# Rescheduling of the W2/Wo weight splitting, the MLP layer-norm scaling, the b2 bias adds and the head moves in a two-layer cross-attention megakernel

A Trainium2 kernel in raw Bass, reviewed for correctness before it was run.

## The reference

~~~python
import numpy as np
import jax
import jax.numpy as jnp
def _softmax(x, axis=-1):
    return jax.nn.softmax(x, axis=axis)
def _gelu(x):
    return jax.nn.gelu(x, approximate=True)
def _silu(x):
    return jax.nn.silu(x)
def _sigmoid(x):
    return jax.nn.sigmoid(x)
def _layernorm(x, axis=-1, eps=1e-05):
    m = jnp.mean(x, axis=axis, keepdims=True)
    v = jnp.var(x, axis=axis, keepdims=True)
    return (x - m) / jnp.sqrt(v + eps)
def _scatter_add(tgt, idx, src, axis=0):
    return tgt.at[idx].add(src)
def _segment_sum(src, seg, n):
    return jax.ops.segment_sum(src, seg, n)
kernel_name = 'mk_xattn_seq_d2_seqx_r2_ca45b9'
def setup_inputs(seed: int=0):
    np.random.seed(seed)
    _w = jnp.asarray
    def _rec_inputs():
        import jax
        import jax.numpy as jnp
        _rk = jax.random.key(seed)
        x = 7.22e-05 + 1 * jax.random.normal(jax.random.fold_in(_rk, 1), (8, 512, 512), jnp.float32)
        _lenS = 512 - jax.random.randint(jax.random.fold_in(_rk, 7), (8,), 0, max(1, 512 // 4) + 1, jnp.int32)
        _lenS2 = 512 - jax.random.randint(jax.random.fold_in(_rk, 8), (8,), 0, max(1, 512 // 4) + 1, jnp.int32)
        _ctx_1024P = jax.random.normal(jax.random.fold_in(_rk, 11), (8, 16, 512), jnp.float32)
        _ctx_1024c = jax.random.dirichlet(jax.random.fold_in(_rk, 511), 0.3 * jnp.ones((16,), jnp.float32), (8, 512))
        _ctx_1024t = jnp.einsum('bsk,bkd->bsd', _ctx_1024c, _ctx_1024P)
        _ctx_1024t = _ctx_1024t * jax.lax.rsqrt(jnp.mean(jnp.square(_ctx_1024t)) + 1e-12) * 0.953939
        ctx_1024 = 4.13588e-05 + 0.999923 * (_ctx_1024t + 0.3 * jax.random.normal(jax.random.fold_in(_rk, 611), (8, 512, 512), jnp.float32))
        return (x, ctx_1024)
    x, ctx_1024 = _rec_inputs()
    def _L0_xattn_setup():
        import jax, jax.numpy as jnp
        import numpy as np
        NH = 16
        key = jax.random.key(seed)
        ks = jax.random.split(key, 5)
        B, N, D = (4, 1024, 512)
        return {'tgt': jax.random.normal(ks[0], (B, N, D), dtype=jnp.float32), 'memory': jax.random.normal(ks[1], (B, N, D), dtype=jnp.float32), 'Wq': jax.random.normal(ks[2], (D, D), dtype=jnp.float32) * (1.0 / np.sqrt(D)), 'Wk': jax.random.normal(ks[3], (D, D), dtype=jnp.float32) * (1.0 / np.sqrt(D)), 'Wv': jax.random.normal(ks[4], (D, D), dtype=jnp.float32) * (1.0 / np.sqrt(D))}
    _L0_xattn_all = _L0_xattn_setup()
    _L0_xattn_in = {k: v for k, v in _L0_xattn_all.items() if k in ('Wq', 'Wk', 'Wv')}
    del _L0_xattn_all
    def _L1_xattn_setup():
        import jax, jax.numpy as jnp
        import numpy as np
        DIM = 512
        HEADS = 16
        HEAD_DIM = DIM // HEADS
        HIDDEN = int(DIM * 4.0)
        SCALE = HEAD_DIM ** (-0.5)
        EPS = 1e-05
        def layer_norm(x, g, b):
            mu = jnp.mean(x, axis=-1, keepdims=True)
            var = jnp.var(x, axis=-1, keepdims=True)
            return (x - mu) * jax.lax.rsqrt(var + EPS) * g + b
        key = jax.random.key(seed)
        ks = jax.random.split(key, 16)
        s = 0.02
        return {'x': jax.random.normal(ks[0], (4, 512, DIM), dtype=jnp.float32), 'y': jax.random.normal(ks[1], (4, 1024, DIM), dtype=jnp.float32), 'gq': jnp.ones((DIM,), jnp.float32), 'bq': jnp.zeros((DIM,), jnp.float32), 'gkv': jnp.ones((DIM,), jnp.float32), 'bkv': jnp.zeros((DIM,), jnp.float32), 'Wq': jax.random.normal(ks[2], (DIM, DIM), jnp.float32) * s, 'Wkv': jax.random.normal(ks[3], (DIM, 2 * DIM), jnp.float32) * s, 'Wproj': jax.random.normal(ks[4], (DIM, DIM), jnp.float32) * s, 'bproj': jnp.zeros((DIM,), jnp.float32), 'gm': jnp.ones((DIM,), jnp.float32), 'bm': jnp.zeros((DIM,), jnp.float32), 'W1': jax.random.normal(ks[5], (DIM, HIDDEN), jnp.float32) * s, 'b1': jnp.zeros((HIDDEN,), jnp.float32), 'W2': jax.random.normal(ks[6], (HIDDEN, DIM), jnp.float32) * s, 'b2': jnp.zeros((DIM,), jnp.float32)}
    _L1_xattn_all = _L1_xattn_setup()
    _L1_xattn_in = {k: v for k, v in _L1_xattn_all.items() if k in ('gq', 'bq', 'gkv', 'bkv', 'Wq', 'Wkv', 'Wproj', 'bproj', 'gm', 'bm', 'W1', 'b1', 'W2', 'b2')}
    del _L1_xattn_all
    return {'x': x, 'ctx_1024': ctx_1024, 'L0_xattn_Wq': _L0_xattn_in['Wq'], 'L0_xattn_Wk': _L0_xattn_in['Wk'], 'L0_xattn_Wv': _L0_xattn_in['Wv'], 'L1_xattn_gq': _L1_xattn_in['gq'], 'L1_xattn_bq': _L1_xattn_in['bq'], 'L1_xattn_gkv': _L1_xattn_in['gkv'], 'L1_xattn_bkv': _L1_xattn_in['bkv'], 'L1_xattn_Wq': _L1_xattn_in['Wq'], 'L1_xattn_Wkv': _L1_xattn_in['Wkv'], 'L1_xattn_Wproj': _L1_xattn_in['Wproj'], 'L1_xattn_bproj': _L1_xattn_in['bproj'], 'L1_xattn_gm': _L1_xattn_in['gm'], 'L1_xattn_bm': _L1_xattn_in['bm'], 'L1_xattn_W1': _L1_xattn_in['W1'], 'L1_xattn_b1': _L1_xattn_in['b1'], 'L1_xattn_W2': _L1_xattn_in['W2'], 'L1_xattn_b2': _L1_xattn_in['b2']}
def reference(x, ctx_1024, L0_xattn_Wq, L0_xattn_Wk, L0_xattn_Wv, L1_xattn_gq, L1_xattn_bq, L1_xattn_gkv, L1_xattn_bkv, L1_xattn_Wq, L1_xattn_Wkv, L1_xattn_Wproj, L1_xattn_bproj, L1_xattn_gm, L1_xattn_bm, L1_xattn_W1, L1_xattn_b1, L1_xattn_W2, L1_xattn_b2):
    import jax
    import jax.numpy as jnp
    def _L0_xattn_ref(tgt, memory, Wq, Wk, Wv):
        import jax, jax.numpy as jnp
        import numpy as np
        NH = 16
        B, N, D = tgt.shape
        dk = D // NH
        scale = 1.0 / np.sqrt(dk)
        q = (tgt @ Wq.T).reshape(B, N, NH, dk).transpose(0, 2, 1, 3)
        k = (memory @ Wk.T).reshape(B, N, NH, dk).transpose(0, 2, 1, 3)
        v = (memory @ Wv.T).reshape(B, N, NH, dk).transpose(0, 2, 1, 3)
        scores = jnp.einsum('bhqd,bhkd->bhqk', q, k) * scale
        probs = jax.nn.softmax(scores, axis=-1)
        att = jnp.einsum('bhqk,bhkd->bhqd', probs, v)
        att = att.transpose(0, 2, 1, 3).reshape(B, N, D)
        tgt2 = att[0]
        return tgt + tgt2
    def _L1_xattn_ref(x, y, gq, bq, gkv, bkv, Wq, Wkv, Wproj, bproj, gm, bm, W1, b1, W2, b2):
        import jax, jax.numpy as jnp
        import numpy as np
        DIM = 512
        HEADS = 16
        HEAD_DIM = DIM // HEADS
        HIDDEN = int(DIM * 4.0)
        SCALE = HEAD_DIM ** (-0.5)
        EPS = 1e-05
        def layer_norm(x, g, b):
            mu = jnp.mean(x, axis=-1, keepdims=True)
            var = jnp.var(x, axis=-1, keepdims=True)
            return (x - mu) * jax.lax.rsqrt(var + EPS) * g + b
        B, M, C = x.shape
        N = y.shape[1]
        xq = layer_norm(x, gq, bq)
        ykv = layer_norm(y, gkv, bkv)
        q = (xq @ Wq).reshape(B, M, HEADS, HEAD_DIM).transpose(0, 2, 1, 3)
        kv = (ykv @ Wkv).reshape(B, N, 2, HEADS, HEAD_DIM).transpose(2, 0, 3, 1, 4)
        k, v = (kv[0], kv[1])
        attn = jax.nn.softmax(jnp.einsum('bhmd,bhnd->bhmn', q, k) * SCALE, axis=-1)
        o = jnp.einsum('bhmn,bhnd->bhmd', attn, v).transpose(0, 2, 1, 3).reshape(B, M, C)
        x = x + o @ Wproj + bproj
        h = layer_norm(x, gm, bm)
        h = jax.nn.gelu(h @ W1 + b1, approximate=False)
        x = x + h @ W2 + b2
        return x
    x = _L0_xattn_ref(x, ctx_1024, L0_xattn_Wq, L0_xattn_Wk, L0_xattn_Wv)
    x = _L1_xattn_ref(x, ctx_1024, L1_xattn_gq, L1_xattn_bq, L1_xattn_gkv, L1_xattn_bkv, L1_xattn_Wq, L1_xattn_Wkv, L1_xattn_Wproj, L1_xattn_bproj, L1_xattn_gm, L1_xattn_bm, L1_xattn_W1, L1_xattn_b1, L1_xattn_W2, L1_xattn_b2)
    return x
_drawn_inputs = setup_inputs
def setup_inputs(seed=0):
    import zlib
    import numpy as np
    out = dict(_drawn_inputs(seed))
    spreads = {'L1_xattn_gq': (1.0, 0.6),
     'L1_xattn_bq': (0.0, 0.8),
     'L1_xattn_gkv': (1.0, 0.6),
     'L1_xattn_bkv': (0.0, 0.463),
     'L1_xattn_bproj': (0.0, 0.1),
     'L1_xattn_gm': (1.0, 0.2),
     'L1_xattn_bm': (0.0, 0.371),
     'L1_xattn_b1': (0.0, 0.1),
     'L1_xattn_b2': (0.0, 0.1)}
    factors = {'L1_xattn_Wq': 8.0}
    for name, (base, spread) in spreads.items():
        noise = np.random.default_rng([zlib.crc32(name.encode()), seed]).standard_normal(out[name].shape)
        drawn = base * np.exp(spread * noise) if base else spread * noise
        out[name] = jnp.asarray(drawn.astype(out[name].dtype))
    for name, factor in factors.items():
        out[name] = (out[name] * factor).astype(out[name].dtype)
    return out
~~~

## The kernel before

This version passed the check below.

Parts that the change does not touch are left out, as marked.

~~~python
import numpy as np
import concourse.bass as bass
from concourse import mybir
F32 = mybir.dt.float32
F32R = mybir.dt.float32r
ACT = mybir.ActivationFunctionType
ALU = mybir.AluOpType
AX = mybir.AxisListType
P = 128
T = 512
D = 512
F = 2048
B = 8
NH = 16
DK = D // NH
FC = D // P
TC = T // P
HC = F // P
G = P // DK
SCALE = float(DK) ** -0.5
EPS = 1e-5
KQ = 3 * DK
KM = KQ + 1
VW = 2 * DK + 1
CH = NH * TC
NP = B + 1
STACK_DMAS = 4
PLACE_DMAS = 2
ROW_DMAS = TC
NCOLS = 6 * FC + HC
GQ, BQ, GKV, BKV, GM, BM = range(6)
SHIFT = 7
WEIGH = 9
POOL_CHUNKS = (0, 2)
STACK_AHEAD = 5
PRE = 6
COST = {"a": 2.0, "tg": 2.0, "ht": 2.0}
def parts_of(kind):
    return 1 if kind in COST else 4
class Plan:
# ... lines 41 to 76 left out
    def build(self):
# ... lines 78 to 116 left out
        def second(n, group):
            return [("y2", n, 4 * group + t) for t in range(TC)]
        def hidden(n, group):
            return [("hid", n, 4 * group + c) for c in range(4)]
        def burst(tick, n, group, units):
# ... lines 122 to 125 left out
        for n in range(2, NP + 1):
# ... lines 127 to 130 left out
            if tail:
# ... lines 132 to 147 left out
                spread([drain + 9], hidden(new, 2), front=True)
                by_chunk(drain + 9, new, 2)
                spread([drain + 10], second(new, 1), front=True)
                spread([drain + 11], hidden(new, 3), front=True)
                by_chunk(drain + 11, new, 3)
                spread([drain + 12], second(new, 2), front=True)
                spread([drain + 13], second(new, 3), front=True)
                self.ticks = drain + 15
                continue
            if old:
                burst(at + 5, old, 2, second(old, 1)[:2])
                spread(range(at + 6, at + 15), second(old, 1)[2:] + hidden(old, 3)[:3])
                spread(range(at + 15, at + 22), outs)
                spread(range(at + 22, at + 24), hidden(old, 3)[3:])
                burst(at + 24, old, 3, second(old, 2)[:2])
                rest = second(old, 2)[2:]
                spread(range(at + 25, at + 40), rest[:1] + turns[:2] + rest[1:] + turns[2:] + hidden(new, 0))
                burst(at + 40, new, 0, second(old, 3)[:2])
                spread(range(at + 41, at + 55), second(old, 3)[2:] + hidden(new, 1))
            else:
                spread(range(at + 15, at + 22), outs)
                spread(range(at + 22, at + 35), queries[-6:])
                spread(range(at + 35, at + 44), turns + hidden(new, 0))
                burst(at + 44, new, 0, [])
                spread(range(at + 45, at + 55), hidden(new, 1))
            burst(at + 55, new, 1, second(new, 0)[:2])
            spread(range(at + 56, at + CH + 5), second(new, 0)[2:] + hidden(new, 2))
    def end(self, *u):
        return self.ends[u][0]
PLAN = Plan()
NO = PLAN.no
TICKS = PLAN.ticks
def listed(pairs):
    out = {}
    for t, x in pairs:
        out.setdefault(t, []).append(x)
    return out
EVACUATED = {}
# ... lines 186 to 188 left out
NORMS = [("y", b) for b in range(B)] + [("x", b) for b in range(B)] + [("h", n) for n in range(1, NP)]
NORM_NO = {u: i for i, u in enumerate(NORMS)}
KQ_NO = {u: i for i, u in enumerate(u for u in PLAN.units if u[0] in ("k", "q"))}
V_NO = {u: i for i, u in enumerate(u for u in PLAN.units if u[0] == "v")}
GELUS = sorted([*PLAN.bursts.items(), *PLAN.by_chunk.items()])
GELU_NO = {u: i for i, u in enumerate(u for t, us in GELUS for u in us)}
G_HALVES = listed([(t + (1 + c if t < PLAN.base[NP] else 0), (n, group, c))
                   for t, us in GELUS for n, group in us for c in range(4)])
STAGED = [("y", b) for b in range(B)] + [("x", b) for b in range(1, B)]
STAGE_NO = {u: i for i, u in enumerate(STAGED)}
def transposed(kind, b):
    return ("a", 2 + b if kind == "y" else 10 + b, FC - 1)
def ready(*u):
    return NO[u] + 1
def emptied(*u):
    t, p = PLAN.ends[u]
    return t + (p == 2)
def norm_ticks(kind, i):
    if kind == "y" or i and kind == "x":
        at = PLAN.end("a", (2 if kind == "y" else 10) + i, 0) - 6
        if i == 0:
            at = PRE + 1
        elif (kind, i) == ("x", 1):
            at = PLAN.gap + 3
        return (at, at, at + 1, at + 1), at + 2, (at + 3, at + 3, at + 4, at + 4)
    if kind == "x":
        at = PLAN.gap + 2
        return (at,) * 4, at, (at + 1,) * 4
    at = tuple(emptied("out", i, t) for t in range(TC))
    return at, at[-1], (at[-1] + 1,) * 4
def norm_tables():
    stats, deviations, scales = [], [], []
    for u in NORMS:
        a, b, c = norm_ticks(*u)
        stats += [(at, (*u, t)) for t, at in enumerate(a)]
        deviations.append((b, u))
        scales += [(at, (*u, t)) for t, at in enumerate(c)]
    return listed(stats), listed(deviations), listed(scales)
STATS, DEVIATIONS, SCALES = norm_tables()
def group_tick(n, g):
    return PLAN.tick_of_pv[n * CH + (g + 1) * G * TC - 1]
def is_last_group(n, g):
    return g == G - 1 and n in (0, NP - 1)
INVERTS, JOINS = [], []
for _n in range(NP):
    for _g in range(G):
        _at = group_tick(_n, _g)
# ... lines 236 to 243 left out
            JOINS += [(_at + 3 + s + (s > 0), (_n, _g, s)) for s in range(4)]
INVERTS, JOINS = listed(INVERTS), listed(JOINS)
WHOLE = ["wk", "wv", "wq"]
WHOLE_LOAD = {"wk": 0, "wv": PRE + 3, "wq": PRE + 11}
WHOLE_HI = listed([(PRE + 1, "wk"), (PRE + 5, "wv"), (PRE + 14, "wq")])
WHOLE_LO = listed([(PRE + 1 + c // 2, ("wk", c)) for c in range(FC)] + [(PRE + 5 + c // 2, ("wv", c))
                  for c in range(FC)] + [(PRE + 14 + c // 2, ("wq", c)) for c in range(FC)])
PIECES = 16
def piece_tick(i):
    return PRE + 19 + 5 * i if i < PIECES // 2 else PLAN.base[1] + 4 + 5 * (i - PIECES // 2)
PIECE_SPLIT = listed([(piece_tick(i), i) for i in range(PIECES)])
X_SUMS = listed([(norm_ticks("x", b)[0][0] - (4 if b > 2 else 3) + t if b > 1 else PLAN.gap + 3, (b, t)) for b in range(1, B) for t in range(TC)])
RES_SUMS = listed([(PLAN.base[n + 1] + (4 if n == 1 else 3) + t, (n, t)) for n in range(1, NP) for t in range(TC)])
BIAS_AT = PLAN.base[2] + 2
WO_AT = PLAN.base[1] + 48
B2_SUMS = listed([(norm_ticks("h", n)[2][0] + 1, n) for n in range(1, NP)])
def sync_tables():
    heads, rows, places, values, stores, stage, res, outs = ([] for _ in range(8))
    for h in range(NP * NH):
        at = PLAN.tick_of_s[h * TC]
        n, g = h // NH, h % NH // G
        stored = max(PLAN.end("k", n, g), PLAN.end("q", n, g)) + 1
        heads.append((max(at - STACK_AHEAD, stored), h))
        rows.append((at + TC, h))
        at = PLAN.tick_of_pv[h * TC + TC - 1]
        places.append((at + (4 if h % G == 0 else 1), h))
    for n in range(NP):
        for g in range(G):
            at = PLAN.tick_of_pv[n * CH + g * G * TC] - 12
# ... lines 273 to 284 left out
SHARED_FROM = PLAN.base[1] + 2
HEADS, ROWS, PLACES, VALUES, STORES, STAGE_LOADS, RES_LOADS, OUT_STORES = sync_tables()
# ... lines 287 to 311 left out
W_LOADS, LATE_W_LOADS = weight_tables()
# ... lines 313 to 317 left out
def xattn_program(nc, x, ctx, l0wq, l0wk, l0wv, wq, wk, wv, wo, w1, w2, cols, bproj, b2, ident, out):
    def scratch(name, shape):
        return nc.dram_tensor(name, shape, F32, kind="Internal").ap()
# ... lines 321 to 325 left out
    place = [-(-nc.sbuf_base // 64) * 64]
    def sb(name, shape, dt, at=None):
        size = 4 * int(np.prod(shape[1:]))
        if at is None:
# ... lines 330 to 382 left out
    assert place[0] <= nc.sbuf_usable_end, (place[0], nc.sbuf_usable_end)
    xres = [xres_a, xres_b]
    l0wk_s = sb("l0wk_s", [P, 2, FC, D], F32R, at=wo_at)
    l0wv_s = sb("l0wv_s", [P, 2, FC, D], F32R, at=oT_at)
    l0wq_s = sb("l0wq_s", [P, 2, FC, D], F32R, at=hT_at)
    wq_s = sb("wq_s", [P, 2, FC, D], F32R, at=hT_at)
    wk_s = sb("wk_s", [P, 2, FC, D], F32R, at=w1_at)
    wv_s = sb("wv_s", [P, 2, FC, D], F32R, at=h_at + 4 * 2 * TC * D)
    l0wk_raw = sb("l0wk_raw", [P, FC, D], F32, at=tgt2_at)
    l0wq_raw = sb("l0wq_raw", [P, FC, D], F32, at=p_at)
    l0wv_raw = sb("l0wv_raw", [P, FC, D], F32, at=p_at + 4 * TC * T)
    whole_raw = sb("whole_raw", [P, FC, D], F32, at=tgt2_at)
    w1_raw = sb("w1_raw", [P, 2, 2, D], F32, at=tgt2_at)
    w2_raw = sb("w2_raw", [P, 2, 2, D], F32, at=ht_at)
    piece_out = sb("piece_out", [P, 2, 2, 2 * D], F32R, at=wo_at)
    o_l0 = sb("o_l0", [P, G, T], F32, at=oT_at)
    kq_out = sb("kq_out", [P, 2, 2, T], F32R, at=xres_at)
    v_out = sb("v_out", [P, 2, NH, VW], F32R, at=xres_b_at)
    xt0 = sb("xt0", [P, TC, D], F32, at=ht_at)
    wo_raw = sb("wo_raw", [P, FC, D], F32, at=ht_at)
    aT = sb("aT", [P, 2, 2, FC, T], F32R, at=g_at)
    stage = sb("stage", [P, 2, TC, D], F32, at=h_at)
    def col(k, c):
        return col_s[:, FC * k + c:FC * k + c + 1]
    ps_s = nc.alloc_psum_tensor("ps_s", [P, 2, T], F32)
    ps_t = nc.alloc_psum_tensor("ps_t", [P, 2, T], F32)
    ps_o = nc.alloc_psum_tensor("ps_o", [P, T], F32)
    ps_d = nc.alloc_psum_tensor("ps_d", [P, 3, T], F32)
# ... lines 411 to 491 left out
    block = block_cm.__enter__()
    def load_values(queue, n, g):
        i = n * G + g
        if i >= 2:
            queue.wait_ge(pv_done, (i - 1) * G * TC)
        if g == 0:
            for c in range(TC):
                j = V_NO["v", n, c]
                queue.wait_ge(v_stored[j % 2], 16 * (j // 2 + 1))
        queue.dma_start(v_s[:, i % 2].rearrange("p c h e -> p c (h e)").bitcast(F32),
                     vd[n, g]).then_inc(v_loaded[i % 2], 16)
    def store(queue, kind, n, i):
        queue.wait_ge(evacuated, ready(kind, n, i))
        if kind == "v":
            j = V_NO[kind, n, i]
# ... lines 507 to 509 left out
        else:
            j = KQ_NO[kind, n, i]
            queue.dma_start((kd if kind == "k" else qd)[n, i * P:i * P + P],
                         kq_out[:, j % 2].bitcast(F32)).then_inc(kq_stored[j % 2], 16)
    def load_stage(queue, kind, b):
        i = STAGE_NO[kind, b]
        if i >= 2:
            queue.wait_ge(unit_ready, ready(*transposed(*STAGED[i - 2])))
        queue.dma_start(stage[:, i % 2], staged_src(kind, b)).then_inc(stage_loaded[i % 2], 16)
    def load_piece(queue, i):
        if i < 2:
            queue.wait_ge(whole_split, len(WHOLE))
        elif i in (PIECES // 2, PIECES // 2 + 1):
            queue.wait_ge(unit_ready, ready("a", 10, FC - 1))
        else:
            queue.wait_ge(piece_split, i - 1)
        src = w1 if i < PIECES // 2 else w2
        c = 2 * (i % (PIECES // 2))
        queue.dma_start((w1_raw if i < PIECES // 2 else w2_raw)[:, i % 2], src[c:c + 2].rearrange("c p e -> p c e"))\
            .then_inc(piece_loaded[i % 2], 16)
    def store_piece(queue, i):
        queue.wait_ge(piece_split, i + 1)
        dst = w1d if i < PIECES // 2 else w2d
        c = 2 * (i % (PIECES // 2))
        queue.dma_start(dst[c:c + 2].rearrange("c p e -> p c e"), piece_out[:, i % 2].bitcast(F32))\
            .then_inc(piece_stored[i % 2], 16)
    def load_residual(queue, n, t):
        if t == 0:
            if n >= 3:
                queue.wait_ge(out_stored[n % 2], 16 * TC * ((n - 1) // 2))
            elif n == 1:
                for s in range(2):
                    queue.wait_ge(v_stored[s], 16 * (NP * TC // 2))
            else:
                for s in range(2):
                    queue.wait_ge(kq_stored[s], 16 * (NP * G))
        queue.dma_start(xres[n % 2][:, t], rows(x, n - 1)[:, t]).then_inc(res_loaded[n % 2], 16)
    def store_out(queue, n, t):
        queue.wait_ge(evacuated, ready("y2", n, 12 + t))
        queue.dma_start(rows(out, n - 1)[:, t], xres[n % 2][:, t]).then_inc(out_stored[n % 2], 16)
    def load_wo(queue):
        queue.wait_ge(piece_split, PIECES)
        queue.dma_start(wo_raw[:], wo).then_inc(wo_loaded, 16)
    @block.sync
    def _(sp):
        def load_stack(h):
            n, g, k = h // NH, h % NH // G, h % G
            own = slice(h % NH * DK, h % NH * DK + DK)
            if h >= G:
                sp.wait_ge(t_ready, (h - G) * TC + TC)
            if k == 0:
                for u in (("k", n, g), ("q", n, g)):
                    i = KQ_NO[u]
                    sp.wait_ge(kq_stored[i % 2], 16 * (i // 2 + 1))
            k_hi = kd[n, own, 0].unsqueeze(1).broadcast_to([DK, 2, T])
            for dst, src in ((q_st[0:2 * DK, k], qd[n, own]), (k_st[0:2 * DK, k], k_hi),
                             (q_st[2 * DK:KQ, k], qd[n, own, 0]), (k_st[2 * DK:KQ, k], kd[n, own, 1])):
# ... lines 567 to 572 left out
        def place_head(h):
            j, done = h % G, h // G
            q = slice(j * DK, j * DK + DK)
            sp.wait_ge(o_moved, h + 1)
            if done:
                sp.wait_ge(o_joined, done)
            if h == 0:
                sp.wait_ge(consts_set, 4)
            sp.dma_start(o_ab[q], o_raw[0:2 * DK, h % 2]).then_inc(o_placed[j], 16)
            sp.dma_start(rs[q.start:q.start + 1], o_raw[2 * DK:VW, h % 2]).then_inc(o_placed[j], 16)
        def load_whole(name):
            i = WHOLE.index(name)
# ... lines 585 to 589 left out
        def load_weight(kind, j):
            sp.wait_ge(unit_ready, ready(*freed_by(kind, j)))
            c = j % HC
            if kind == "w1":
# ... lines 594 to 605 left out
        sp.dma_start(bp_s[:], bproj.partition_broadcast(P)).then_inc(const_loaded, 16)
        sp.dma_start(b2_s[:], b2.partition_broadcast(P)).then_inc(const_loaded, 16)
        for tick in range(TICKS):
            for h in ROWS.get(tick, []):
# ... lines 610 to 621 left out
            for n, t in OUT_STORES.get(tick, []):
                if n == NP - 1:
                    store_out(sp, n, t)
            for kind, b in STAGE_LOADS.get(tick, []) if early else ():
                load_stage(sp, kind, b)
            if tick == PRE:
                load_stage(sp, "y", 1)
            for name, at in WHOLE_LOAD.items():
                if tick == at:
                    load_whole(name)
            for i in range(PIECES // 2):
                if tick == piece_tick(i) - 3:
                    load_piece(sp, i)
                if tick == piece_tick(i) + 2:
                    store_piece(sp, i)
        last = NP - 1
        sp.wait_ge(out_stored[last % 2], 16 * TC * (last // 2))
        sp.wait_ge(out_stored[(last - 1) % 2], 16 * TC * (last // 2))
    @block.tensor
    def _(pe):
        def transposes(u, src):
            for t in range(TC):
                ins = nc.tensor.transpose(bank(u)[:, t * P:t * P + P], src(t), id_s[:])
            ins.then_inc(unit_ready, 1)
        def part(kind, n, c, i):
            u = (kind, n, c)
            if i == 0 and NO[u] >= 3:
                pe.wait_ge(evacuated, NO[u] - 2)
            if kind == "a":
# ... lines 651 to 654 left out
                if c == 0:
# ... lines 656 to 659 left out
                    else:
                        pe.wait_ge(normed, NORM_NO["y" if n < 10 else "x", (n - 2) % B] + 1)
                transposes(u, lambda t: src[:, t, c * P:c * P + P])
                return
# ... lines 664 to 667 left out
            if kind == "ht":
                if c == 0:
                    pe.wait_ge(normed, NORM_NO["h", n] + 1)
                transposes(u, lambda t: ht[:, t, c * P:c * P + P])
                return
            if kind in ("k", "q", "v"):
                act = (1 if kind == "q" else 0) if n == 0 else (9 if kind == "q" else 1) + n
                if c == 0:
                    pe.wait_ge(evacuated, ready("a", act, i))
                src = aT[:, act % 2]
                if n == 0:
# ... lines 679 to 695 left out
            elif kind == "hid":
# ... lines 697 to 699 left out
                if c == 0:
                    pe.wait_ge(evacuated, ready("ht", n, i))
                lhs, rhs = [w1_r[:, j % W1_RING, i, a] for a in range(2)], [hT[:, b, i] for b in range(2)]
            else:
# ... lines 704 to 706 left out
                if t == 0:
                    pe.wait_ge(g_lo, 4 * done + i + 1)
                    pe.wait_ge(w2_loaded[j % W2_RING], 16 * (j // W2_RING + 1))
                lhs = [g_s[:, done % 2, a, i, t * P:t * P + P] for a in range(2)]
# ... lines 711 to 713 left out
            if i == 3:
                ins.then_inc(unit_ready, 1)
        def fill(tick, at):
            for kind, n, c, i in PLAN.fill.get((tick, at), []):
                part(kind, n, c, i)
        def values(s):
            h, c = divmod(s, TC)
            group = h // G
            if c == 0:
                if h:
                    pe.wait_ge(o_moved, h)
                if h % G == 0:
                    pe.wait_ge(v_loaded[group % 2], 16 * (group // 2 + 1))
# ... lines 727 to 730 left out
            for m, src in enumerate((p_hi, p_lo)):
                ins = nc.tensor.matmul(ps_o[0:VW], v_s[:, group % 2, c, h % G], src[:, c],
                                       start=(c == 0 and m == 0), stop=(c == TC - 1 and m == 1))
            ins.then_inc(pv_done, 1)
        pe.wait_ge(ident_loaded, 16)
        for tick in range(TICKS):
# ... lines 737 to 770 left out
    def _(act):
        def plain(u, dst, src):
            act.wait_ge(unit_ready, NO[u] + 1)
            act.activation(dst, src, ACT.Identity).then_inc(hi_ready, 1)
        def affine(u, dst, gain, bias, c):
            act.wait_ge(unit_ready, NO[u] + 1)
            act.activation(dst, bank(u), ACT.Identity, bias=col(bias, c), scale=col(gain, c))
            act.activation(bank(u), bank(u), ACT.Identity, bias=col(bias, c), scale=col(gain, c))\
# ... lines 779 to 801 left out
        def load_weight(kind, j):
            u = freed_by(kind, j)
            if u:
                act.wait_ge(unit_ready, ready(*u))
            elif kind == "w1" and j == 0:
                act.wait_ge(unit_ready, ready("k", NP - 1, G - 1))
                for r in range(2):
                    act.wait_ge(piece_stored[r], 16 * (PIECES // 2))
            elif kind == "w2" and j == 0:
                act.wait_ge(unit_ready, ready("a", 9 + B, FC - 1))
            c = j % HC
            if kind == "w1":
                act.dma_start(w1_r[:, j % W1_RING].rearrange("p k a j -> p (k a j)").bitcast(F32), w1d[c])\
                    .then_inc(w1_loaded[j % W1_RING], 16)
            else:
                act.dma_start(w2_r[:, j % W2_RING].rearrange("p a j -> p (a j)").bitcast(F32), w2d[c])\
                    .then_inc(w2_loaded[j % W2_RING], 16)
        def scaled(kind, i, t):
            no = NORM_NO[kind, i]
            if t == 0:
                act.wait_ge(ln_shift, no + 1)
                if (kind, i) == ("y", 0):
                    act.wait_ge(unit_ready, ready("a", 0, FC - 1))
                elif kind == "h" and i == 1:
                    act.wait_ge(wo_split, FC)
                elif kind == "h":
                    act.wait_ge(unit_ready, ready("ht", i - 1, FC - 1))
            src, dst = (xres[i % 2], ht) if kind == "h" else (source(kind, i),) * 2
            ins = act.activation(dst[:, t], src[:, t], ACT.Identity, bias=shift[:, no % 2, t:t + 1],
                                 scale=rstd[:, no % 2, t:t + 1])
            if t == TC - 1:
                ins.then_inc(normed, 1)
        def l0_weights(name, dst, raw):
            act.wait_ge(l0_loaded[name], 16)
            act.activation(dst[:, 0], raw[:], ACT.Identity).then_inc(l0_hi, 1)
        for tick in range(TICKS):
            for u in EVACUATED.get((tick, False), []):
                evacuate(*u)
            for n, group in PLAN.bursts.get(tick, []):
                done = GELU_NO[n, group]
                act.wait_ge(evacuated, ready("hid", n, 4 * group + 3))
                act.activation(h_st[:], h_st[:], ACT.Gelu).then_inc(gelu_done, 4)
            s = PLAN.t_at.get(tick)
            if s is not None:
                c = s % TC
                act.wait_ge(t_ready, s + 1)
                if s >= TC:
                    act.wait_ge(pv_done, s + 1 - TC)
                if s == 0:
                    act.wait_ge(l0_split, 3)
                act.activation(p_hi[:, c], ps_t[:, c % 2], ACT.Exp, scale=SCALE)
                whole = ps_t[:, c % 2]
                if c in POOL_CHUNKS:
                    own = by_gpsimd(s) - 1
                    whole = p_full[:, own % 2]
                    if own >= 2:
                        act.wait_ge(p_pool_split, own - 1)
                act.activation(whole, ps_t[:, c % 2], ACT.Exp, scale=SCALE).then_inc(p_exp, 1)
            s = PLAN.pv_at.get(tick)
            if s is not None and s % TC == TC - 1:
                h = s // TC
                act.wait_ge(pv_done, s + 1)
                if h >= 2:
                    act.wait_ge(o_placed[(h - 2) % G], ((h - 2) // G + 1) * (16 * PLACE_DMAS))
                act.activation(o_raw[0:VW, h % 2], ps_o[0:VW], ACT.Identity).then_inc(o_moved, 1)
            for u in EVACUATED.get((tick, True), []):
                evacuate(*u)
            for n, group, c in G_HALVES.get(tick, []):
                done = GELU_NO[n, group]
                if (n, group) in PLAN.by_chunk.get(tick, []):
                    act.wait_ge(evacuated, ready("hid", n, 4 * group + c))
                    act.activation(h_st[:, c], h_st[:, c], ACT.Gelu).then_inc(gelu_done, 1)
                act.wait_ge(gelu_done, 4 * done + c + 1)
                act.activation(g_s[:, done % 2, 0, c], h_st[:, c], ACT.Identity).then_inc(g_hi, 1)
            late = tick >= SHARED_FROM
            for u in STORES.get(tick, []) if late else ():
# ... lines 878 to 880 left out
            for n, g in VALUES.get(tick, []) if late else ():
                load_values(act, n, g)
            for n, t in OUT_STORES.get(tick, []):
                if n < NP - 1:
                    store_out(act, n, t)
            for n, t in RES_LOADS.get(tick, []):
                load_residual(act, n, t)
            for kind, b in STAGE_LOADS.get(tick, []) if late else ():
                load_stage(act, kind, b)
            for i in range(PIECES // 2, PIECES):
                if tick == piece_tick(i) - 3:
                    load_piece(act, i)
                if tick == piece_tick(i) + 4:
                    store_piece(act, i)
            if tick == WO_AT - 4:
                load_wo(act)
            for kind, i, t in SCALES.get(tick, []):
                scaled(kind, i, t)
            if tick == 0:
                l0_weights("l0wk", l0wk_s, l0wk_raw)
            if tick == 1:
                l0_weights("l0wq", l0wq_s, l0wq_raw)
            if tick == 2:
                l0_weights("l0wv", l0wv_s, l0wv_raw)
            for name in WHOLE_HI.get(tick, []):
                if name == "wq":
                    act.wait_ge(unit_ready, ready("q", 0, G - 1))
                act.wait_ge(whole_loaded, 16 * (WHOLE.index(name) + 1))
                act.activation(whole_s[name][:, 0], whole_raw[:], ACT.Identity).then_inc(whole_hi, 1)
    @block.vector
    def _(dve):
# ... lines 912 to 914 left out
        def evacuate(kind, n, c):
# ... lines 916 to 927 left out
            elif kind == "tg":
                dve.wait_ge(unit_ready, NO[u] + 1)
                if c == 0:
                    dve.wait_ge(piece_split, PIECES // 2)
                added, own = bank(u).rearrange("p (t d) -> p t d", t=TC), slice(c * P, c * P + P)
                dve.tensor_copy(tgt2[:, :, own], added)
                dve.tensor_tensor(xt0[:, :, own], xt0[:, :, own], added, ALU.add).then_inc(evacuated, 1)
            elif kind == "out":
                if c == 0:
                    dve.wait_ge(res_summed, n)
                dve.wait_ge(unit_ready, NO[u] + 1)
                dve.tensor_tensor(xres[n % 2][:, c], bank(u), xres[n % 2][:, c], ALU.add).then_inc(evacuated, 1)
            elif kind == "hid":
                done = GELU_NO[n, c // 4]
                if done:
                    dve.wait_ge(g_lo, 4 * done - 3 + c % 4)
                dve.wait_ge(unit_ready, NO[u] + 1)
                dve.tensor_scalar(h_st[:, c % 4], bank(u), col_s[:, 6 * FC + c:6 * FC + c + 1], None,
                                  ALU.add).then_inc(evacuated, 1)
            else:
                if c < TC:
                    dve.wait_ge(b2_summed, n)
                dve.wait_ge(unit_ready, NO[u] + 1)
                t = c % TC
                dve.tensor_tensor(xres[n % 2][:, t], bank(u), xres[n % 2][:, t], ALU.add).then_inc(evacuated, 1)
        def statistics(kind, i, t):
            src, no = source(kind, i), NORM_NO[kind, i]
            if kind == "h":
                dve.wait_ge(evacuated, ready("out", i, t))
            elif t == 0:
                if kind == "y":
# ... lines 959 to 961 left out
                else:
                    dve.wait_ge(evacuated, ready("tg", 0, G - 1))
            dve.bn_stats(stats[:, t], src[:, t])
            if t < TC - 1:
# ... lines 966 to 972 left out
        def invert(n, g, step):
            done = n * G + g
            if step == 0:
                for j in range(G):
                    dve.wait_ge(o_placed[j], (done + 1) * (16 * PLACE_DMAS))
                dve.transpose(rs_t[:], rs[:]).then_inc(inv_own, 1)
            elif step == 1:
                dve.wait_ge(inv_own, done * 2 + 1)
                sums = rs_t[:].rearrange("p (b e) -> p b e", e=DK)[:, :, 0]
                dve.reciprocal(rinv[:], sums).then_inc(inv_own, 1)
            elif step == 2:
                dve.wait_ge(inv_own, done * 2 + 2)
                dve.tensor_copy(rs_t[:].rearrange("p (b e) -> p b e", e=DK),
                                rinv[:].unsqueeze(2).broadcast_to([P, T // DK, DK])).then_inc(inv_copied, 1)
            else:
                dve.wait_ge(inv_copied, done + 1)
                dve.transpose(rs[:], rs_t[:]).then_inc(inv_ready, 1)
        def l0_weights(name, order, dst, raw):
# ... lines 991 to 994 left out
        dve.memset(rs_t[:], 1.0).then_inc(consts_set, 1)
        dve.memset(v_out[:, :, :, 2 * DK:VW].bitcast(F32), 1.0).then_inc(consts_set, 1)
        dve.memset(negmax[:].bitcast(F32), 0.0)
        dve.drain()
# ... lines 999 to 1031 left out
    def _(pool):
# ... lines 1033 to 1039 left out
        def piece(i):
            if i == 0:
                pool.wait_ge(unit_ready, ready("k", 0, G - 1))
            if i >= 2:
                pool.wait_ge(piece_stored[i % 2], 16 * (i // 2))
# ... lines 1045 to 1047 left out
            pool.tensor_tensor(piece_view(i, 1), piece_in(i), piece_view(i, 0).bitcast(F32), ALU.subtract)\
                .then_inc(piece_split, 1)
        def split_wo(c):
            if c == 0:
                pool.wait_ge(wo_loaded, 16)
                for r in range(2):
                    pool.wait_ge(piece_stored[r], 16 * (PIECES // 2))
            pool.tensor_copy(wo_s[:, 0, c], wo_raw[:, c]).then_inc(wo_hi, 1)
            pool.wait_ge(wo_hi, c + 1)
            pool.tensor_tensor(wo_s[:, 1, c], wo_raw[:, c], wo_s[:, 0, c].bitcast(F32), ALU.subtract)\
                .then_inc(wo_split, 1)
        def inverse_deviation(kind, i):
            no = NORM_NO[kind, i]
            pool.wait_ge(ln_var, no + 1)
            if no >= 2:
                pool.wait_ge(normed, no - 1)
            if no:
                pool.wait_ge(ln_shift, no)
            pool.tensor_tensor(var_e[:], mv[:, no % 2, :, 1], eps_s[:], ALU.add).then_inc(ln_eps, 1)
            pool.tensor_scalar(m_mean[:], mv[:, no % 2, :, 0], -1.0, None, ALU.mult).then_inc(ln_minus, 1)
            pool.wait_ge(ln_eps, no + 1)
            pool.tensor_tensor(rstd[:, no % 2], var_e[:], m_half[:], ALU.pow).then_inc(ln_rstd, 1)
# ... lines 1070 to 1072 left out
        def join(n, g, step):
            done = n * G + g
            if step == 0:
                for j in range(G):
                    pool.wait_ge(o_placed[j], (done + 1) * (16 * PLACE_DMAS))
                pool.tensor_tensor(o_a, o_a, o_b, ALU.add).then_inc(join_own, 1)
            elif step == 1:
                pool.wait_ge(join_own, done * 3 + 1)
                pool.wait_ge(inv_ready, done + 1)
                if n == 0:
                    if g == 0:
                        pool.wait_ge(unit_ready, ready("v", 0, TC - 1))
                    pool.tensor_tensor(o_l0[:, g], o_a, rs[:], ALU.mult).then_inc(o_joined, 1)
                    pool.sem_inc(join_own, 2)
                    return
                if g == 0:
                    pool.wait_ge(unit_ready, ready("tg", 0, G - 1) if n == 1 else ready("out", n - 1, TC - 1))
                pool.tensor_tensor(oT[:, 0, g], o_a, rs[:], ALU.mult).then_inc(join_own, 1)
            elif step == 2 and n:
                pool.tensor_tensor(o_a, o_a, rs[:], ALU.mult).then_inc(join_own, 1)
            elif step == 3 and n:
                pool.wait_ge(join_own, done * 3 + 3)
                pool.tensor_tensor(oT[:, 1, g], o_a, oT[:, 0, g].bitcast(F32), ALU.subtract).then_inc(o_joined, 1)
        pool.memset(m_half[:], -0.5).then_inc(half_set, 1)
        pool.memset(eps_s[:], EPS).then_inc(half_set, 1)
        pool.wait_ge(half_set, 2)
        for tick in range(TICKS):
            s = PLAN.t_at.get(tick)
            if s is not None and s % TC in POOL_CHUNKS:
                c = s % TC
                if s == POOL_CHUNKS[0]:
                    pool.wait_ge(l0_split, 3)
# ... lines 1105 to 1110 left out
            for n, group, c in G_HALVES.get(tick, []):
                done = GELU_NO[n, group]
                pool.wait_ge(g_hi, 4 * done + c + 1)
                pool.tensor_tensor(g_s[:, done % 2, 1, c], h_st[:, c], g_s[:, done % 2, 0, c].bitcast(F32),
                                   ALU.subtract).then_inc(g_lo, 1)
# ... lines 1116 to 1119 left out
            for b, t in X_SUMS.get(tick, []):
                i = STAGE_NO["x", b]
                buf = stage[:, i % 2]
                if t == 0:
                    pool.wait_ge(stage_loaded[i % 2], 16 * (i // 2 + 1))
                    if b == 1:
                        pool.wait_ge(evacuated, ready("tg", 0, G - 1))
                ins = pool.tensor_tensor(buf[:, t], buf[:, t], tgt2[:, t], ALU.add)
                if t == TC - 1:
                    ins.then_inc(x_summed, 1)
            if BIAS_AT <= tick < BIAS_AT + TC:
                t = tick - BIAS_AT
                if t == 0:
                    pool.wait_ge(const_loaded, 48)
                pool.tensor_tensor(tgt2[:, t], tgt2[:, t], bp_s[:], ALU.add).then_inc(bias_added, 1)
            for n, t in RES_SUMS.get(tick, []):
                if t == 0:
                    pool.wait_ge(res_loaded[n % 2], 16 * TC * ((n + 1) // 2))
                    pool.wait_ge(bias_added, TC if n > 1 else 1)
                elif n == 1:
                    pool.wait_ge(bias_added, t + 1)
                ins = pool.tensor_tensor(xres[n % 2][:, t], xres[n % 2][:, t], tgt2[:, t], ALU.add)
                if t == TC - 1:
                    ins.then_inc(res_summed, 1)
            for n in B2_SUMS.get(tick, []):
                pool.wait_ge(normed, NORM_NO["h", n] + 1)
                pool.tensor_tensor(xres[n % 2][:], xres[n % 2][:], b2_s[:].unsqueeze(1).broadcast_to([P, TC, D]),
                                   ALU.add).then_inc(b2_summed, 1)
            for c in range(FC):
                if tick == WO_AT + 2 * c:
                    split_wo(c)
    block_cm.__exit__(None, None, None)
def kernel(x, ctx_1024, L0_xattn_Wq, L0_xattn_Wk, L0_xattn_Wv, L1_xattn_gq, L1_xattn_bq, L1_xattn_gkv,
           L1_xattn_bkv, L1_xattn_Wq, L1_xattn_Wkv, L1_xattn_Wproj, L1_xattn_bproj, L1_xattn_gm,
           L1_xattn_bm, L1_xattn_W1, L1_xattn_b1, L1_xattn_W2, L1_xattn_b2):
    import concourse.bacc as bacc
    from concourse.bass_utils import run_bass_kernel_spmd
# ... lines 1157 to 1183 left out
    args = [nc.dram_tensor(name, a.shape, mybir.dt.from_np(a.dtype), kind="ExternalInput").ap()
            for name, a in arrays.items()]
    out = nc.dram_tensor("out", (B, T, D), F32, kind="ExternalOutput").ap()
# ... lines 1187 to 1190 left out
~~~

## The change

The change evens out engine load around the gap between the two layers and inside each steady pass. The W2 split moves from the second pass to just before the gap, using the still-idle second half of `oT` as staging and the sync queue for its DMAs, so Wo can also be loaded and split earlier. The layer-norm scaling before the MLP is spread over two ticks, with its transposes placed behind the pending second-matmul units, and the b2 add becomes four per-row-block adds with a per-block semaphore count. On ticks holding a Gelu burst, ScalarE evacuates the finished head before the burst, so the PV accumulator is freed sooner.

~~~diff
--- before.py
+++ after.py
@@ -160,9 +160,9 @@
                 spread(range(at + 15, at + 22), outs)
                 spread(range(at + 22, at + 24), hidden(old, 3)[3:])
                 burst(at + 24, old, 3, second(old, 2)[:2])
                 rest = second(old, 2)[2:]
-                spread(range(at + 25, at + 40), rest[:1] + turns[:2] + rest[1:] + turns[2:] + hidden(new, 0))
+                spread(range(at + 25, at + 40), rest + turns + hidden(new, 0))
                 burst(at + 40, new, 0, second(old, 3)[:2])
                 spread(range(at + 41, at + 55), second(old, 3)[2:] + hidden(new, 1))
             else:
                 spread(range(at + 15, at + 22), outs)
@@ -214,9 +214,9 @@
     if kind == "x":
         at = PLAN.gap + 2
         return (at,) * 4, at, (at + 1,) * 4
     at = tuple(emptied("out", i, t) for t in range(TC))
-    return at, at[-1], (at[-1] + 1,) * 4
+    return at, at[-1], tuple(at[-1] + (1 if i == NP - 1 else k) for k in (3, 3, 4, 4))
 def norm_tables():
     stats, deviations, scales = [], [], []
     for u in NORMS:
         a, b, c = norm_ticks(*u)
@@ -249,15 +249,16 @@
 WHOLE_LO = listed([(PRE + 1 + c // 2, ("wk", c)) for c in range(FC)] + [(PRE + 5 + c // 2, ("wv", c))
                   for c in range(FC)] + [(PRE + 14 + c // 2, ("wq", c)) for c in range(FC)])
 PIECES = 16
 def piece_tick(i):
-    return PRE + 19 + 5 * i if i < PIECES // 2 else PLAN.base[1] + 4 + 5 * (i - PIECES // 2)
+    return PRE + 19 + 5 * i if i < PIECES // 2 else PLAN.gap - 11 + 2 * (i - PIECES // 2)
 PIECE_SPLIT = listed([(piece_tick(i), i) for i in range(PIECES)])
 X_SUMS = listed([(norm_ticks("x", b)[0][0] - (4 if b > 2 else 3) + t if b > 1 else PLAN.gap + 3, (b, t)) for b in range(1, B) for t in range(TC)])
 RES_SUMS = listed([(PLAN.base[n + 1] + (4 if n == 1 else 3) + t, (n, t)) for n in range(1, NP) for t in range(TC)])
 BIAS_AT = PLAN.base[2] + 2
-WO_AT = PLAN.base[1] + 48
-B2_SUMS = listed([(norm_ticks("h", n)[2][0] + 1, n) for n in range(1, NP)])
+WO_AT = PLAN.base[1] + 24
+B2_SUMS = listed([(PLAN.base[n + 1] + 32 + 2 * t if n < NP - 1 else norm_ticks("h", n)[2][-1] + 1 + t, (n, t))
+                  for n in range(1, NP) for t in range(TC)])
 def sync_tables():
     heads, rows, places, values, stores, stage, res, outs = ([] for _ in range(8))
     for h in range(NP * NH):
         at = PLAN.tick_of_s[h * TC]
@@ -392,9 +393,9 @@
     l0wq_raw = sb("l0wq_raw", [P, FC, D], F32, at=p_at)
     l0wv_raw = sb("l0wv_raw", [P, FC, D], F32, at=p_at + 4 * TC * T)
     whole_raw = sb("whole_raw", [P, FC, D], F32, at=tgt2_at)
     w1_raw = sb("w1_raw", [P, 2, 2, D], F32, at=tgt2_at)
-    w2_raw = sb("w2_raw", [P, 2, 2, D], F32, at=ht_at)
+    w2_raw = sb("w2_raw", [P, 2, 2, D], F32, at=oT_at + 4 * FC * T)
     piece_out = sb("piece_out", [P, 2, 2, 2 * D], F32R, at=wo_at)
     o_l0 = sb("o_l0", [P, G, T], F32, at=oT_at)
     kq_out = sb("kq_out", [P, 2, 2, T], F32R, at=xres_at)
     v_out = sb("v_out", [P, 2, NH, VW], F32R, at=xres_b_at)
@@ -519,9 +520,9 @@
     def load_piece(queue, i):
         if i < 2:
             queue.wait_ge(whole_split, len(WHOLE))
         elif i in (PIECES // 2, PIECES // 2 + 1):
-            queue.wait_ge(unit_ready, ready("a", 10, FC - 1))
+            queue.wait_ge(unit_ready, ready("v", 0, TC - 1))
         else:
             queue.wait_ge(piece_split, i - 1)
         src = w1 if i < PIECES // 2 else w2
         c = 2 * (i % (PIECES // 2))
@@ -547,9 +548,9 @@
     def store_out(queue, n, t):
         queue.wait_ge(evacuated, ready("y2", n, 12 + t))
         queue.dma_start(rows(out, n - 1)[:, t], xres[n % 2][:, t]).then_inc(out_stored[n % 2], 16)
     def load_wo(queue):
-        queue.wait_ge(piece_split, PIECES)
+        queue.wait_ge(unit_ready, ready("a", 10, FC - 1))
         queue.dma_start(wo_raw[:], wo).then_inc(wo_loaded, 16)
     @block.sync
     def _(sp):
         def load_stack(h):
@@ -628,12 +629,12 @@
                 load_stage(sp, "y", 1)
             for name, at in WHOLE_LOAD.items():
                 if tick == at:
                     load_whole(name)
-            for i in range(PIECES // 2):
-                if tick == piece_tick(i) - 3:
+            for i in range(PIECES):
+                if tick == piece_tick(i) - (3 if i < PIECES // 2 else 2):
                     load_piece(sp, i)
-                if tick == piece_tick(i) + 2:
+                if tick == piece_tick(i) + (2 if i < PIECES // 2 else 1):
                     store_piece(sp, i)
         last = NP - 1
         sp.wait_ge(out_stored[last % 2], 16 * TC * (last // 2))
         sp.wait_ge(out_stored[(last - 1) % 2], 16 * TC * (last // 2))
@@ -815,8 +816,13 @@
                     .then_inc(w1_loaded[j % W1_RING], 16)
             else:
                 act.dma_start(w2_r[:, j % W2_RING].rearrange("p a j -> p (a j)").bitcast(F32), w2d[c])\
                     .then_inc(w2_loaded[j % W2_RING], 16)
+        def move_head(h):
+            act.wait_ge(pv_done, h * TC + TC)
+            if h >= 2:
+                act.wait_ge(o_placed[(h - 2) % G], ((h - 2) // G + 1) * (16 * PLACE_DMAS))
+            act.activation(o_raw[0:VW, h % 2], ps_o[0:VW], ACT.Identity).then_inc(o_moved, 1)
         def scaled(kind, i, t):
             no = NORM_NO[kind, i]
             if t == 0:
                 act.wait_ge(ln_shift, no + 1)
@@ -836,8 +842,12 @@
             act.activation(dst[:, 0], raw[:], ACT.Identity).then_inc(l0_hi, 1)
         for tick in range(TICKS):
             for u in EVACUATED.get((tick, False), []):
                 evacuate(*u)
+            weighted = PLAN.pv_at.get(tick)
+            head_ends = weighted is not None and weighted % TC == TC - 1
+            if head_ends and tick in PLAN.bursts:
+                move_head(weighted // TC)
             for n, group in PLAN.bursts.get(tick, []):
                 done = GELU_NO[n, group]
                 act.wait_ge(evacuated, ready("hid", n, 4 * group + 3))
                 act.activation(h_st[:], h_st[:], ACT.Gelu).then_inc(gelu_done, 4)
@@ -856,15 +866,10 @@
                     whole = p_full[:, own % 2]
                     if own >= 2:
                         act.wait_ge(p_pool_split, own - 1)
                 act.activation(whole, ps_t[:, c % 2], ACT.Exp, scale=SCALE).then_inc(p_exp, 1)
-            s = PLAN.pv_at.get(tick)
-            if s is not None and s % TC == TC - 1:
-                h = s // TC
-                act.wait_ge(pv_done, s + 1)
-                if h >= 2:
-                    act.wait_ge(o_placed[(h - 2) % G], ((h - 2) // G + 1) * (16 * PLACE_DMAS))
-                act.activation(o_raw[0:VW, h % 2], ps_o[0:VW], ACT.Identity).then_inc(o_moved, 1)
+            if head_ends and tick not in PLAN.bursts:
+                move_head(weighted // TC)
             for u in EVACUATED.get((tick, True), []):
                 evacuate(*u)
             for n, group, c in G_HALVES.get(tick, []):
                 done = GELU_NO[n, group]
@@ -886,13 +891,8 @@
             for n, t in RES_LOADS.get(tick, []):
                 load_residual(act, n, t)
             for kind, b in STAGE_LOADS.get(tick, []) if late else ():
                 load_stage(act, kind, b)
-            for i in range(PIECES // 2, PIECES):
-                if tick == piece_tick(i) - 3:
-                    load_piece(act, i)
-                if tick == piece_tick(i) + 4:
-                    store_piece(act, i)
             if tick == WO_AT - 4:
                 load_wo(act)
             for kind, i, t in SCALES.get(tick, []):
                 scaled(kind, i, t)
@@ -945,9 +945,9 @@
                 dve.tensor_scalar(h_st[:, c % 4], bank(u), col_s[:, 6 * FC + c:6 * FC + c + 1], None,
                                   ALU.add).then_inc(evacuated, 1)
             else:
                 if c < TC:
-                    dve.wait_ge(b2_summed, n)
+                    dve.wait_ge(b2_summed, (n - 1) * TC + c + 1)
                 dve.wait_ge(unit_ready, NO[u] + 1)
                 t = c % TC
                 dve.tensor_tensor(xres[n % 2][:, t], bank(u), xres[n % 2][:, t], ALU.add).then_inc(evacuated, 1)
         def statistics(kind, i, t):
@@ -1091,8 +1091,10 @@
             elif step == 2 and n:
                 pool.tensor_tensor(o_a, o_a, rs[:], ALU.mult).then_inc(join_own, 1)
             elif step == 3 and n:
                 pool.wait_ge(join_own, done * 3 + 3)
+                if done == G:
+                    pool.wait_ge(piece_split, PIECES)
                 pool.tensor_tensor(oT[:, 1, g], o_a, oT[:, 0, g].bitcast(F32), ALU.subtract).then_inc(o_joined, 1)
         pool.memset(m_half[:], -0.5).then_inc(half_set, 1)
         pool.memset(eps_s[:], EPS).then_inc(half_set, 1)
         pool.wait_ge(half_set, 2)
@@ -1140,12 +1142,12 @@
                     pool.wait_ge(bias_added, t + 1)
                 ins = pool.tensor_tensor(xres[n % 2][:, t], xres[n % 2][:, t], tgt2[:, t], ALU.add)
                 if t == TC - 1:
                     ins.then_inc(res_summed, 1)
-            for n in B2_SUMS.get(tick, []):
-                pool.wait_ge(normed, NORM_NO["h", n] + 1)
-                pool.tensor_tensor(xres[n % 2][:], xres[n % 2][:], b2_s[:].unsqueeze(1).broadcast_to([P, TC, D]),
-                                   ALU.add).then_inc(b2_summed, 1)
+            for n, t in B2_SUMS.get(tick, []):
+                if t == 0:
+                    pool.wait_ge(normed, NORM_NO["h", n] + 1)
+                pool.tensor_tensor(xres[n % 2][:, t], xres[n % 2][:, t], b2_s[:], ALU.add).then_inc(b2_summed, 1)
             for c in range(FC):
                 if tick == WO_AT + 2 * c:
                     split_wo(c)
     block_cm.__exit__(None, None, None)
~~~

## The check

The check is the build for the chip, then a run in the instruction-level simulator with its race detector on. The run must end, and the outputs must be finite and agree with the reference within bounds. The ways it can end:

A. it passes
B. a data race: two accesses to the same memory (SBUF, PSUM or DRAM) that nothing orders, a PSUM bank conflict among them
C. a semaphore race: a wait that different increments can meet, or an increment or clear that is not ordered with a wait and can change what the wait sees
D. deadlock or hang: instructions wait on each other for ever, whether the build finds the cycle, the simulator stops, or the run times out
E. NaN or inf turns up in an output or on the way
F. wrong values: finite, but they differ from the reference by more than the check allows
G. a read of memory that was never written or still holds another tile's data, or an access out of bounds
H. the build refuses the kernel: no space, an operand or instruction that the hardware rules do not allow, or a check of the builder such as low-precision accumulation
I. the chip stops the program with an error

## The review, before the run

**`w2_raw` in its new place.** It takes 2·2·512·4 = 8192 bytes at `oT_at + 4 * FC * T`, which is exactly `oT[:, 1]`.
- `o_l0` (4·512·4 = 8192 bytes) stays in the first half.
- The earlier tenant is the low half of `l0wv_s`, read by the `("v", 0, *)` units. The loads of pieces 8 and 9 wait on `ready("v", 0, TC - 1)`, so that is ordered.
- The later tenant is `oT[:, 1, g]`, first written by step 3 of `join(1, 0)`. That step has `if done == G: pool.wait_ge(piece_split, PIECES)`, and G = 4 is n = 1, g = 0. Pool passes piece 15 at `gap + 3`, before that join, so it does not wait on its own future.

**Piece semaphores.** Pieces 8 and 9 no longer wait for anything that implies pieces 6 and 7 were consumed. Two loads sharing `piece_loaded[0]` in flight would be a semaphore race.
- Sync's own order closes this. `store_piece(7)` waits `piece_split >= 8` at tick PRE+56 = 62.
- Load 8 is at `gap - 13`. The gap must follow the last n = 0 PV, about 6+63+9 = 78, so load 8 falls at about 66 or later.
- Later loads wait `piece_split >= i - 1`.
- `piece_out` is guarded by `piece_stored[i % 2] >= 16 * (i // 2)` as before.

**Sync and Pool waiting on each other.** Pool's piece at tick T needs sync at T−2 (load) and T−3 (store of piece i−2). Sync's store at T+1 needs Pool at T. `place_head` needs joins about three ticks older. No cycle appears.

**Wo.** `wo_raw` now shares `ht_at` only with `xt0` and `ht`. `ready("a", 10, FC - 1)` covers the last read of `xt0`, and the writers precede it through `normed`. `split_wo` still waits for both `piece_stored` counts at 128 before overwriting `piece_out`. `scaled("h", 1)` still waits `wo_split`. The first W1 load waits for all sixteen stores before any W2 load on that queue.

**Norm and transposes.** The last `out` empties by `at + 22`, so the scales fall at `at + 25` and `at + 26`. `rest` costs 24 of 80 over 15 ticks, so the `ht` units start near `at + 29`. ScalarE therefore scales before it evacuates them. In the first MLP pass the turns start at `at + 35`.

**b2.** The adds run at `at + 32` to `at + 38`, after `normed`, while y2 group 0 starts at `at + 55`. DVE waits `(n - 1) * TC + c + 1`. One producer increments four times per n, in order, so the count is right, and the slices match `b2_s[:]`.

**`move_head` before the burst.** Head ends fall at offsets that are multiples of 4, so bursts at 24, 40 and 44 are affected.
- `Exp` of that tick now comes after a wait on that tick's PV. The PV uses a chunk exponentiated two ticks earlier (`WEIGH - SHIFT`), so it does not need the delayed `Exp`.
- The remaining cycle would be a PE fill before the PV waiting for a DVE evacuation queued behind DVE's wait on that `Exp`. At 40, y2(12) and y2(13) need hid(1) and hid(2), evacuated by 39. At 24 they need out(2) and out(3), evacuated by 22. At 44 there are no units.
- `o_moved` order and the `o_placed` guard are unchanged.

**Least trusted place: the tail.** The last batch's b2 adds are at `at[-1] + 2 + t`, so the fourth is at `at[-1] + 5`, behind `G_HALVES` in Pool's tick. Hidden group 2 is at `drain + 9`, and its DVE evacuation follows y2 group 0, which waits for that fourth add. A deadlock needs `at[-1] >= drain + 4`. One stage per tick backwards gives y2 at +8, hid 1 at +7, hid 0 at +6 and `ht` at +5, hence scales by +4 and `at[-1] <= drain + 3`. The fourth add is then at `drain + 8`, one tick clear. The exact lines are not shown.

**Numerics and build.** The arithmetic and its operands are unchanged, the new alias fits its region, and no new operand form appears.

Chances: A 72%, B 7%, C 3%, D 11%, E 1%, F 3%, G 1%, H 1%, I 1%.

Forecast: A

## The result

The version passed the check. It also gave the right result on a Trainium2 chip.

## Which parts matter

Each of these was run through the same check:

- the change without its part at lines 523 to 551 (from `queue.wait_ge(unit_ready, ready("a", 10, FC - 1))`) of the kernel before: deadlocked ("DeadlockException: Deadlock detected! / simulate(): machine quiescent with 52 timeline(s) still parked — deadlock: /   core 0 I-13936: parked on SemWait { wait: SyncWait { sync_type: semaphore, id: 126, ant_name: Some("kq_stored_1"), wait_mode: sem_ge_imm, wait_value: Some(224), wait_reg: None }, receive_overhead_ns: 4 }")

## Why

**What the runs decide.** The full change passed the check and gave the right result on a chip. One reduced version was run. It kept the old waits in `load_piece` and `load_wo` and deadlocked, so at least one of the two new waits is needed. The run does not separate the two.

**The load wait.** The change moves pieces 8 to 15 from ScalarE's queue to sync and starts them at `piece_tick(8) - 2`, which is `gap - 13`. The new line `queue.wait_ge(unit_ready, ready("v", 0, TC - 1))` names a unit of layer 0 that its PV matmuls need anyway. It also protects the right bytes, because `w2_raw` lies on the low half of `l0wv_s`, which those units read.

**How the old wait would close a cycle.**
- In sync's code order, the load of piece 8 comes first. The `place_head` DMAs of the last layer-0 head come later, if the last PV of n = 0 is no more than thirteen ticks before the gap, whose definition is left out.
- Unit `("a", 10, FC - 1)` needs the norm of x batch 0. The statistics for it wait for `ready("tg", 0, G - 1)`.
- The `tg` units, whose PE lines are left out, take the joined layer-0 output, and `join` waits for `o_placed`, which only `place_head` on sync raises.
- Sync, parked at the earlier load, would therefore hold the later DMAs on which its own wait depends. While these loads sat on ScalarE, sync was free to place the heads. The tick matters as well as the queue: in the tick tables Pool's split of piece 8, which needs this load, is at `gap - 11`, ahead of the deviation of x batch 0 at `gap + 2`, which `("a", 10, FC - 1)` also needs, so Pool's order closes a cycle too.

**The printed wait.** The value 224 on `kq_stored_1` is 16·14, so fourteen stores from that slot are wanted. That fits a stalled store queue: ScalarE takes these stores only from `SHARED_FROM` on, and the sync side is left out. The message does not say which engine or line was parked, and 52 timelines were. The cycles above are read from code.

**`piece_loaded` counts.** Pieces 6 and 8 share a semaphore. `store_piece(7)` waits for `piece_split` at 8 and stands at tick 6+19+35+2 = 62 on sync. Load 8 follows it if `gap - 13` is at least 62; in a tie the ascending loop still puts store 7 first. The definition of `gap` is left out. With load 8 ahead of `store_piece(6)`, or load 9 ahead of `store_piece(7)`, two loads could fill one count (not run).

**The upper half of `oT`.** `oT[:, 1, 0]` overwrites part of `w2_raw`. The line `if done == G: pool.wait_ge(piece_split, PIECES)` makes Pool wait for its own last split at the first such write, and later joins follow in program order. Piece 15 is at `gap + 3`, ahead of that join in Pool's order; the reverse order would make Pool wait on itself (not run).

**`wo_raw`.** `ready("a", 10, FC - 1)` covers the last read of `xt0`, the earlier tenant at `ht_at`; `scaled` for `h` 1 still waits for `wo_split` before it writes `ht` there. ScalarE reaches it at `base[1] + 20`.

**b2.** Each n now gives four increments, in Pool order, and DVE waits for `(n - 1) * TC + c + 1`. The old threshold `n` could be met before the needed rows were summed (not run). `normed` is raised only after the fourth block is scaled, so waiting at `t == 0` protects all four reads of `xres`.

**Head moves and norm turns.** `move_head` keeps the `o_placed` guard and is called once per head end, in one of two exclusive branches, so the `o_moved` counts are unchanged. The `ht` turns now follow `rest`, behind scales that fall up to three ticks later. The pass shows these orders end; no run isolates them.

## On a chip

The version gave the right result on a chip, but that is one timing. The Trainium skill's page "DMA: Bandwidth & Descriptors" says that two DMAs in flight on one semaphore can fill its count with early completions, so at the switch from W1 to W2 the piece loads rely on sync's code order, with the wait in `store_piece(7)`, to keep loads 6 and 8, and 7 and 9, apart. That order rests on the code shown, apart from the value of `gap`, which is left out.

## The review in hindsight

The forecast was right. What carried it was tracing `w2_raw` to its old and new tenants, closing the `piece_loaded` sharing with `store_piece(7)`, and recounting `b2_summed`.

There is one real gap. For the new wait in `load_piece`, the review asked what it does to the `piece_loaded` counts and whether it protects the bytes: "The loads of pieces 8 and 9 wait on `ready("v", 0, TC - 1)`, so that is ordered." It did not ask whether sync, which now carries these loads, can afford to park there. "Sync and Pool waiting on each other" checks piece loads against piece stores and gives `place_head` one sentence. The reduced run deadlocked with the old waits, so liveness is what the two new waits, taken together, bought. The chain from `("a", 10)` through the norm of x, `tg` and `join` to `o_placed` is in the code shown, apart from some lines, among them the PE lines of `tg` and the value of `gap`.

The place it trusted least, the tail, was not tested by any run with a part left out.

## What to carry to other kernels

When DMAs move to another queue or to an earlier tick, recheck every wait in front of them for liveness as well as for data order. List what that queue, and the engine that consumes the data, issue later in code order, and follow the awaited event back to see whether it needs any of it. Here the version with both old waits deadlocked and the version with both new ones passed.
